# A change to a kernel

A Trainium2 kernel in Tile for eight cores. Each change is traced through the code before it is run; then its result is given, and at the end why.

## The inputs

From the reference program:

~~~python
kernel_name = 'mk_metaformer_d1_conv_nhwc384_1a5eb8'
_drawn_inputs = setup_float32
def setup_float32(seed: int = 0):
    np.random.seed(seed)
    _w = jnp.asarray
    def _rec_inputs():
        import jax
        import jax.numpy as jnp
        _gk = jax.random.key(0)
        x = -0.0005963 + 1.001 * jax.random.normal(jax.random.fold_in(_gk, 1), (8, 32, 32, 384), jnp.float32)
        return x
    x = _rec_inputs()
    def _L0_conv_setup():
        import jax, jax.numpy as jnp
        import numpy as np
        B, H, W, DIM = (8, 32, 32, 384)
        HEAD_DIM = 32
        NUM_HEADS = DIM // HEAD_DIM
        ATTN_DIM = NUM_HEADS * HEAD_DIM
        GP_NUM = 20
        key = jax.random.key(0)
        k1, k2, k3, k4 = jax.random.split(key, 4)
        x = jax.random.normal(k1, (B, H, W, DIM), dtype=jnp.float32)
        W_qkv = jax.random.normal(k2, (DIM, 3 * ATTN_DIM), dtype=jnp.float32) * DIM ** (-0.5)
        gp_w = jax.random.normal(k3, (GP_NUM, DIM), dtype=jnp.float32) * DIM ** (-0.5)
        t_param = jnp.ones((1,), dtype=jnp.float32)
        W_proj = jax.random.normal(k4, (ATTN_DIM, DIM), dtype=jnp.float32) * ATTN_DIM ** (-0.5)
        return {'x': x, 'W_qkv': W_qkv, 'gp_w': gp_w, 't_param': t_param, 'W_proj': W_proj}
    _L0_conv_all = _L0_conv_setup()
    _L0_conv_in = {k: v for k, v in _L0_conv_all.items() if k in ('W_qkv', 'gp_w', 't_param', 'W_proj', )}
    del _L0_conv_all
    def _L0_ffn_setup():
        import jax, jax.numpy as jnp
        import numpy as np
        D_MODEL = 384
        D_FF = 1536
        key = jax.random.key(0)
        k_x, k1, k2, k3, k4 = jax.random.split(key, 5)
        std = 0.02
        return {'x': jax.random.normal(k_x, (16, 2048, D_MODEL), dtype=jnp.float32), 'c_fc_1': std * jax.random.normal(k1, (1536, 32), dtype=jnp.float32), 'c_fc_2': std * jax.random.normal(k2, (1, 12), dtype=jnp.float32), 'c_proj_1': std * jax.random.normal(k3, (32, 1536), dtype=jnp.float32), 'c_proj_2': std * jax.random.normal(k4, (12, 1), dtype=jnp.float32)}
    _L0_ffn_all = _L0_ffn_setup()
    _L0_ffn_in = {k: v for k, v in _L0_ffn_all.items() if k in ('c_fc_1', 'c_fc_2', 'c_proj_1', 'c_proj_2', )}
    del _L0_ffn_all
    return {
        "x": x,
        "L0_conv_W_qkv": _L0_conv_in["W_qkv"],
        "L0_conv_gp_w": _L0_conv_in["gp_w"],
        "L0_conv_t_param": _L0_conv_in["t_param"],
        "L0_conv_W_proj": _L0_conv_in["W_proj"],
        "L0_ffn_c_fc_1": _L0_ffn_in["c_fc_1"],
        "L0_ffn_c_fc_2": _L0_ffn_in["c_fc_2"],
        "L0_ffn_c_proj_1": _L0_ffn_in["c_proj_1"],
        "L0_ffn_c_proj_2": _L0_ffn_in["c_proj_2"],
    }
def setup_float32(seed=0):
    import zlib
    import numpy as np
    out = dict(_drawn_inputs(seed))
    spreads = {}
    factors = {'L0_conv_gp_w': 8.0,
     'L0_ffn_c_fc_1': 8.0,
     'L0_ffn_c_fc_2': 8.0,
     'L0_ffn_c_proj_1': 8.0,
     'L0_ffn_c_proj_2': 8.0}
    for name, (base, spread) in spreads.items():
        noise = np.random.default_rng([zlib.crc32(name.encode()), seed]).standard_normal(out[name].shape)
        drawn = base * np.exp(spread * noise) if base else spread * noise
        out[name] = jnp.asarray(drawn.astype(out[name].dtype))
    for name, factor in factors.items():
        out[name] = (out[name] * factor).astype(out[name].dtype)
    return out
def setup_inputs():
    return {k: jnp.asarray(v).astype(jnp.bfloat16) for k, v in setup_float32(0).items()}
~~~

## The kernel

This version passes the check below.

~~~python
from concourse import mybir
from concourse.masks import make_identity
from concourse.replica_groups import get_cc_xor_peer_info
BF = mybir.dt.bfloat16
F32 = mybir.dt.float32
AF = mybir.ActivationFunctionType
ALU = mybir.AluOpType
AX = mybir.AxisListType
NH = 12
NT = 8
GP = 20
SCALE = 32.0 ** -0.5
LEAD0 = 12
LEAD = 15
EARLY = 10
SEQ = [0, 2, 1, 3, 4, 6, 5, 7, 8, 10, 9, 11]
NDUP = 4
def input_shard_spec():
    return {"x": (("core_a", "core_b", "hbm"), None, None, None)}
def kernel(tc, ins, outs):
    nc = tc.nc
    x = ins["x"]
    out = outs[0]
    with tc.sbuf_pool(name="sb", bufs=1) as sb, tc.psum_pool(name="ps", bufs=2) as ps, \
            tc.sbuf_pool(name="wk", bufs=2) as wk:
        epool_cm = tc.sbuf_pool(name="ep", bufs=1)
        ep = epool_cm.__enter__()
        def pst(tag, dt=F32):
            n = 1024 if tag == "g" else 512
            return ps.tile([128, n if dt == F32 else 2 * n], dt, name="ps_" + tag, tag=tag,
                           bufs=2 if tag in "sg" else 1)
        xsb = sb.tile([128, NT, 416], BF, name="xsb")
        xv = x[0].rearrange("h w c -> (h w) c").rearrange("(t p) c -> p t c", p=128)
        tp = sb.tile([128, 1], BF, name="tp")
        wx = sb.tile([128, 3, 1184], BF, name="wx")
        gpin = sb.tile([GP, NH, 32], BF, name="gpin")
        wpx = sb.tile([128, NH, 416], BF, name="wpx")
        f1 = sb.tile([128, 12, 32], BF, name="f1")
        p1 = sb.tile([32, 1536], BF, name="p1")
        c2 = sb.tile([32, 12], BF, name="c2")
        c2p = sb.tile([128, 12], BF, name="c2p")
        for t2 in range(4):
            eng = nc.sync if t2 % 2 == 0 else nc.scalar
            eng.dma_start(out=xsb[:, 2 * t2:2 * t2 + 2, 0:384], in_=xv[:, 2 * t2:2 * t2 + 2, :])
        nc.scalar.dma_start(out=tp[:], in_=ins["L0_conv_t_param"][:].unsqueeze(0).broadcast_to([128, 1]))
        nc.sync.dma_start(out=wx[:, :, 0:1152], in_=ins["L0_conv_W_qkv"].rearrange("(k p) c -> p k c", p=128))
        nc.scalar.dma_start(out=gpin[:], in_=ins["L0_conv_gp_w"][:, :].flatten().rearrange("(h g d) -> g h d", h=NH, g=GP))
        nc.sync.dma_start(out=c2[:], in_=ins["L0_ffn_c_fc_2"][:, :].broadcast_to([32, 12]))
        nc.sync.dma_start(out=c2p[:], in_=ins["L0_ffn_c_proj_2"].rearrange("e o -> o e").broadcast_to([128, 12]))
        for q in range(4):
            nc.sync.dma_start(out=wpx[32 * q:32 * q + 32, :, 0:384],
                              in_=ins["L0_conv_W_proj"].rearrange("(h d) c -> d h c", d=32))
        nc.sync.dma_start(out=f1[:], in_=ins["L0_ffn_c_fc_1"].rearrange("(i p) j -> p i j", p=128))
        nc.sync.dma_start(out=p1[:], in_=ins["L0_ffn_c_proj_1"][:, :])
        ident = sb.tile([128, 128], BF, name="ident")
        make_identity(nc, ident[:])
        mhalf = sb.tile([128, 4], F32, name="mhalf")
        nc.gpsimd.memset(mhalf[:], -0.5)
        ones = sb.tile([128, 64], BF, name="ones")
        nc.vector.memset(ones[:], 1.0)
        bd = sb.tile([128, 3, 4, GP], BF, name="bd")
        nc.vector.memset(bd[:], 0.0)
        gwt = sb.tile([128, NT, NH, 32], BF, name="gwt")
        nc.gpsimd.memset(gwt[:, :, :, GP:32], 0.0)
        gwzt = ep.tile([128, 2, 2, NT, 4, 32], BF, name="gwzt")
        nc.gpsimd.memset(gwzt[:], 0.0)
        tf = sb.tile([128, 4], F32, name="tf")
        nc.vector.tensor_scalar(tf[:, 0:1], tp[:], -1.0, None, ALU.mult)
        nc.vector.tensor_tensor(tf[:, 1:2], tp[:], tf[:, 0:1], ALU.min)
        nc.scalar.activation(tf[:, 1:2], tf[:, 1:2], AF.Exp)
        nc.scalar.activation(tf[:, 1:2], tf[:, 1:2], AF.Ln, bias=1.0)
        nc.scalar.activation(tf[:, 3:4], tf[:, 1:2], AF.Exp)
        nc.vector.tensor_scalar(tf[:, 0:1], tp[:], 0.0, None, ALU.max)
        nc.vector.tensor_tensor(tf[:, 2:3], tf[:, 0:1], tf[:, 1:2], ALU.add)
        rt = sb.tile([128, 1], F32, name="rt")
        nc.vector.reciprocal(rt[:], tf[:, 2:3])
        mv = sb.tile([128, NT, 2], F32, name="mv")
        rstd = sb.tile([128, NT], F32, name="rstd")
        std = sb.tile([128, NT], F32, name="std")
        xh = sb.tile([128, NT, 384], BF, name="xh")
        for t in range(NT):
            st = wk.tile([128, 6], F32, name="st", bufs=4)
            nc.vector.bn_stats(st[:], xsb[:, t, 0:384])
            nc.vector.bn_aggr(mv[:, t, :], st[:])
            if t % 4 == 3:
                a = slice(t - 3, t + 1)
                nc.gpsimd.tensor_scalar(rstd[:, a], mv[:, a, 1], 1e-6, None, ALU.add)
                nc.gpsimd.tensor_tensor(rstd[:, a], rstd[:, a], mhalf[:, 0:4], ALU.pow)
                for u in range(t - 3, t + 1):
                    nc.vector.tensor_scalar(xh[:, u, :], xsb[:, u, 0:384], mv[:, u, 0:1], rstd[:, u:u + 1],
                                            ALU.subtract, ALU.mult)
        nc.vector.reciprocal(std[:], rstd[:])
        xT = sb.tile([128, 3, 1024], BF, name="xT")
        for kc in range(3):
            p = pst(["s", "s", "z"][kc], BF)
            for t in range(NT):
                nc.tensor.transpose(p[:, t * 128:(t + 1) * 128], xh[:, t, kc * 128:(kc + 1) * 128], ident[:])
            if kc == 1:
                nc.scalar.copy(xT[:, kc, :], p[:])
            else:
                nc.vector.tensor_copy(xT[:, kc, :], p[:])
        pg = pst("p", BF)
        for Q in range(3):
            nc.tensor.transpose(pg[:, Q * 32:Q * 32 + GP], gpin[:, 4 * Q:4 * Q + 4, :].rearrange("g h d -> g (h d)"),
                                ident[0:GP, 0:GP])
        for j in range(4):
            r = slice(32 * j, 32 * j + 32)
            nc.vector.tensor_copy(bd[r, :, j, :], pg[r, 0:96].rearrange("p (q g) -> p q g", q=3)[:, :, 0:GP])
        qkT = sb.tile([128, 3328], F32, name="qkT", tag="big", bufs=1)
        qkv_ = qkT[:].bitcast(BF)[:, 0:6144].rearrange("p (q w n) -> p q w n", q=3, w=2)
        qkR = ep.tile([128, 3, 2, 1024], BF, name="qkR")
        def rot_qk(Q):
            for a, b in ((0, 64), (64, 0)):
                nc.sync.dma_start(out=qkR[a:a + 64, Q, :, :], in_=qkv_[b:b + 64, Q, :, :])
        def qk_half(Q, w, half, tag, eng, p=None, po=0):
            if p is None:
                p = pst(tag)
            for kc in range(3):
                nc.tensor.matmul(p[:, po:po + 512], lhsT=wx[:, kc, w * 384 + Q * 128:w * 384 + Q * 128 + 128],
                                 rhs=xT[:, kc, half * 512:half * 512 + 512], start=(kc == 0), stop=(kc == 2))
            d = qkv_[:, Q, w, half * 512:half * 512 + 512]
            if eng == "a":
                nc.scalar.copy(d, p[:, po:po + 512])
            else:
                nc.vector.tensor_copy(d, p[:, po:po + 512])
        E = {}
        Z = {}
        GT = {}
        GZ = {}
        D = {}
        PVP = {}
        VV = {}
        rz = sb.tile([128, NH, NT], F32, name="rz")
        gwT = sb.tile([128, 3, 1024], BF, name="gwT")
        gwR = ep.tile([128, 3, 1024], BF, name="gwR")
        vsb = sb.tile([128, NT, 384], BF, name="vsb")
        outT = sb.tile([128, NH, 256], BF, name="outT")
        def s_half(h, mt, half):
            Q, j = divmod(SEQ[h], 4)
            src = qkv_
            if half == 0:
                E[h, mt] = ep.tile([128, 1024], BF, name="E", tag="E", bufs=27)
            elif h > 0 or mt >= NDUP:
                j = (j + 2) % 4
                src = qkR
            r = slice(32 * j, 32 * j + 32)
            p = pst("s")
            nc.tensor.matmul(p[:], lhsT=src[r, Q, 1, mt * 128:mt * 128 + 128],
                             rhs=src[r, Q, 0, half * 512:half * 512 + 512], start=True, stop=True)
            nc.scalar.activation(E[h, mt][:, half * 512:half * 512 + 512], p[:], AF.Exp, scale=SCALE)
        def z_part(h, mt):
            if mt == 0:
                Z[h] = pst("z")
            for nt in range(NT):
                nc.tensor.matmul(Z[h][:, nt * 64:nt * 64 + 64], lhsT=E[h, mt][:, nt * 128:nt * 128 + 128], rhs=ones[:],
                                 start=(mt == 0 and nt == 0), stop=(mt == NT - 1), skip_group_check=True)
        def gz_buf(h):
            return gwzt[:, SEQ[h] % 2, (h // 4 * 2 + h % 2) % 2]
        def z_rec(h):
            hd = SEQ[h]
            a = hd % 2
            nc.vector.reciprocal(rz[:, h, :], Z[h][:].rearrange("p (t c) -> p t c", c=64)[:, :, 0])
            gz = gz_buf(h)
            for k in (a, a + 2):
                nc.gpsimd.tensor_tensor(gz[:, :, k, 0:GP], gwt[:, :, hd, 0:GP],
                                        rz[:, h, :].unsqueeze(2).to_broadcast([128, NT, GP]), ALU.mult)
        def z_tr(h):
            p = pst("s", BF)
            gz = gz_buf(h)
            for nt in range(NT):
                nc.tensor.transpose(p[:, nt * 128:nt * 128 + 128], gz[:, nt, :, :].rearrange("p k g -> p (k g)"), ident[:])
            GT[h] = ep.tile([128, 1024], BF, name="gzT", bufs=2)
            nc.scalar.copy(GT[h][:], p[:])
        def g_half(h, mt, half):
            Q, j = divmod(SEQ[h], 4)
            src = gwT
            if half == 0:
                GZ[h, mt] = pst("g")
            else:
                j = (j + 2) % 4
                src = gwR
            r = slice(32 * j, 32 * j + GP)
            nc.tensor.matmul(GZ[h, mt][:, half * 512:half * 512 + 512], lhsT=src[r, Q, mt * 128:mt * 128 + 128],
                             rhs=GT[h][r, half * 512:half * 512 + 512], start=True, stop=True)
        def ttr(h, mt):
            if mt == 0:
                D[h] = wk.tile([128, NT], F32, name="D", bufs=3)
            e = E[h, mt]
            nc.vector.tensor_tensor_reduce(out=e[:], in0=GZ[h, mt][:], in1=e[:], scale=1.0, scalar=1e-8, op0=ALU.mult,
                                           op1=ALU.add, accum_out=D[h][:, mt:mt + 1])
        def vprep(h, a, b):
            rd = wk.tile([128, NT], F32, name="rd", bufs=3)
            n = b - a
            nc.vector.reciprocal(rd[:, 0:n], D[h][:, a:b])
            vv = wk.tile([128, 4, 32], BF, name="vv", bufs=3)
            nc.gpsimd.tensor_tensor(vv[:, 0:n, :], vsb[:, a:b, 32 * SEQ[h]:32 * SEQ[h] + 32],
                                    rd[:, 0:n].unsqueeze(2).to_broadcast([128, n, 32]), ALU.mult)
            for m in range(a, b):
                VV[h, m] = vv[:, m - a, :]
        def pv(h, mt):
            if mt == 0:
                PVP[h] = pst("p")
            for q in range(4):
                nc.tensor.matmul(PVP[h][32 * q:32 * q + 32, 0:256], lhsT=VV[h, mt],
                                 rhs=E[h, mt][:, q * 256:q * 256 + 256], start=(mt == 0), stop=(mt == NT - 1),
                                 tile_position=(0, 32 * q), skip_group_check=True)
        def pv_evac(h):
            nc.scalar.copy(outT[:, SEQ[h], :], PVP[h][:, 0:256])
        LGE = {}
        def lg_part(Q, half, p=None, po=0):
            if p is None:
                p = pst("s")
            for u in range(4):
                t = 4 * half + u
                nc.tensor.matmul(p[:, po + u * 80:po + u * 80 + 80], lhsT=qkv_[:, Q, 0, t * 128:t * 128 + 128],
                                 rhs=bd[:, Q, :, :].rearrange("p j g -> p (j g)"), start=True, stop=True,
                                 skip_group_check=True)
            lg = wk.tile([128, 16, GP], BF, name="lge")
            nc.scalar.activation(lg[:].rearrange("p a g -> p (a g)"), p[:, po:po + 320], AF.Exp, scale=rt[:])
            LGE[Q, half] = lg
        gsum = sb.tile([128, 3, 2, 16], F32, name="gsum")
        def lg_norm(Q, half):
            lg = LGE[Q, half]
            s = gsum[:, Q, half, :]
            nc.vector.reduce_sum(s, lg[:], axis=AX.X)
            nc.vector.reciprocal(s, s)
            nc.gpsimd.tensor_tensor(gwt[:, 4 * half:4 * half + 4, 4 * Q:4 * Q + 4, 0:GP],
                                    lg[:].rearrange("p (t j) g -> p t j g", t=4),
                                    s.rearrange("p (t j) -> p t j", t=4).unsqueeze(3).to_broadcast([128, 4, 4, GP]), ALU.mult)
        def lg_tr(Q, eng):
            p = pst("s", BF)
            for t in range(NT):
                nc.tensor.transpose(p[:, t * 128:t * 128 + 128],
                                    gwt[:, t, 4 * Q:4 * Q + 4, :].rearrange("p j g -> p (j g)"), ident[:])
            if eng == "a":
                nc.scalar.copy(gwT[:, Q, :], p[:])
            else:
                nc.vector.tensor_copy(gwT[:, Q, :], p[:])
            for a, b in ((0, 64), (64, 0)):
                nc.sync.dma_start(out=gwR[a:a + 64, Q, :], in_=gwT[b:b + 64, Q, :])
        K1 = sb.tile([32, 32, 12], BF, name="K1")
        K2 = sb.tile([128, 32, 12], BF, name="K2")
        cs = sb.tile([32, 1], F32, name="cs")
        nc.gpsimd.affine_select(out=K1[:], in_=c2[:].unsqueeze(1).to_broadcast([32, 32, 12]), pattern=[[-1, 32], [0, 12]],
                                compare_op=ALU.is_equal, fill=0.0, base=0, channel_multiplier=1)
        def make_m():
            nc.vector.reduce_sum(cs[:], c2[:], axis=AX.X)
            nc.vector.tensor_scalar(cs[:], cs[:], 1.0 / 384.0, None, ALU.mult)
            nc.vector.tensor_scalar(K1[:], K1[:], cs[:], None, ALU.subtract)
            pm = pst("p", BF)
            for kc in range(3):
                nc.tensor.transpose(pm[:, kc * 32:kc * 32 + 32],
                                    K1[:].rearrange("p j e -> p (j e)")[:, kc * 128:kc * 128 + 128], ident[0:32, 0:32])
            nc.vector.tensor_copy(wx[:, :, 1152:1184], pm[:, 0:96].rearrange("p (k j) -> p k j", k=3))
        p = pst("g")
        qk_half(0, 0, 0, None, "a", p, 0)
        qk_half(0, 0, 1, None, "v", p, 512)
        p = pst("g")
        qk_half(0, 1, 0, None, "a", p, 0)
        qk_half(0, 1, 1, None, "v", p, 512)
        rot_qk(0)
        make_m()
        def e_full(e):
            h, mt = divmod(e, NT)
            s_half(h, mt, 0)
            s_half(h, mt, 1)
            if e >= 1:
                z_part(*divmod(e - 1, NT))
        for e in range(0, 5):
            e_full(e)
        lgp = pst("g")
        for half in range(2):
            lg_part(0, half, lgp, 512 * half)
        for half in range(2):
            lg_norm(0, half)
        for t2 in range(4):
            p = pst("g")
            for u in range(2):
                t = 2 * t2 + u
                for kc in range(3):
                    nc.tensor.matmul(p[:, u * 512:u * 512 + 416], lhsT=xT[:, kc, t * 128:t * 128 + 128],
                                     rhs=wx[:, kc, 768:1184], start=(kc == 0), stop=(kc == 2))
            pv3 = p[:].rearrange("p (u c) -> p u c", u=2)
            nc.vector.tensor_copy(vsb[:, 2 * t2:2 * t2 + 2, :], pv3[:, :, 0:384])
            for u in range(2):
                t = 2 * t2 + u
                nc.vector.tensor_scalar(xsb[:, t, 384:416], pv3[:, u, 384:416], std[:, t:t + 1], None, ALU.mult)
            if t2 == 0:
                lg_tr(0, "v")
            e_full(5 + t2)
        z_rec(0)
        e_full(9)
        z_tr(0)
        for e in range(10, LEAD0):
            e_full(e)
        f1T = sb.tile([64, 6, 128], BF, name="f1T")
        p1T = sb.tile([128, 12, 32], BF, name="p1T")
        WPT = wk.tile([128, 3, 384], BF, name="wpT", bufs=1)
        def x_f1():
            p = pst("s", BF)
            for k in range(6):
                nc.tensor.transpose(p[0:64, k * 128:k * 128 + 128], f1[:, 2 * k:2 * k + 2, :].rearrange("p i j -> p (i j)"),
                                    ident[:])
            nc.scalar.copy(f1T[:].rearrange("p k i -> p (k i)"), p[0:64, 0:768])
        def x_p1():
            p = pst("s", BF)
            for i in range(12):
                nc.tensor.transpose(p[:, i * 32:i * 32 + 32], p1[:, i * 128:i * 128 + 128], ident[0:32, 0:32])
            nc.scalar.copy(p1T[:].rearrange("p i j -> p (i j)"), p[:, 0:384])
        def x_wpt(kc):
            p = pst("s", BF)
            for h in range(NH):
                nc.tensor.transpose(p[:, h * 32:h * 32 + 32], wpx[0:32, h, kc * 128:kc * 128 + 128], ident[0:32, 0:32])
            nc.scalar.copy(WPT[:, kc, :], p[:, 0:384])
        WPP = {}
        def x_wpm(part):
            if part == 0:
                WPP["p"] = pst("s")
            p = WPP["p"]
            for h in range(6 * part, 6 * part + 6):
                for kc in range(3):
                    for q in range(4):
                        nc.tensor.matmul(p[32 * q:32 * q + 32, h * 32:h * 32 + 32], lhsT=WPT[:, kc, 32 * h:32 * h + 32],
                                         rhs=wx[:, kc, 1152:1184], start=(h == 0 and kc == 0), stop=(kc == 2),
                                         tile_position=(0, 32 * q), skip_group_check=True)
            if part == 1:
                nc.scalar.copy(wpx[:, :, 384:416], p[:, 0:384].rearrange("p (h j) -> p h j", h=NH))
        def x_k2():
            for r in range(4):
                rr = slice(32 * r, 32 * r + 32)
                nc.gpsimd.affine_select(out=K2[rr], in_=c2p[rr].unsqueeze(1).to_broadcast([32, 32, 12]),
                                        pattern=[[-1, 32], [0, 12]], compare_op=ALU.is_equal, fill=0.0, base=0,
                                        channel_multiplier=1)
        dummy = sb.tile([128, 1], F32, name="dummy")
        t32 = {}
        def x_gelu_table():
            nc.scalar.activation(dummy[:], tf[:, 3:4], AF.Gelu)
        PA = {}
        def x_proj(pair, part):
            ts = [(0, 2), (4, 6), (1, 3), (5, 7)][pair]
            if not t32:
                t32["t"] = sb.tile([128, 3328], F32, name="t32", tag="big", bufs=1)
            if part == 0:
                for t in ts:
                    PA[t] = pst("s")
            for h in range(5 * part, 5 * part + 5):
                for t in ts:
                    q = t // 2
                    nc.tensor.matmul(PA[t][:, 0:416], lhsT=outT[32 * q:32 * q + 32, SEQ[h], (t % 2) * 128:(t % 2) * 128 + 128],
                                     rhs=wpx[32 * q:32 * q + 32, SEQ[h], :], start=(h == 0), stop=False, skip_group_check=True)
            if part == 1:
                for t in ts:
                    nc.tensor.matmul(PA[t][:, 0:416], lhsT=ident[:], rhs=xsb[:, t, :], start=False, stop=True,
                                     skip_group_check=True)
                    nc.scalar.copy(t32["t"][:, t * 416:t * 416 + 416], PA[t][:, 0:416])
        extras = {}
        def add(s, f, *a):
            extras.setdefault(s, []).append((f, a))
        sidx = 2
        for w in range(2):
            for half in range(2):
                add(sidx, qk_half, 1, w, half, "s", "a")
                sidx += 2
        add(9, rot_qk, 1)
        add(10, lg_part, 1, 0)
        add(11, lg_part, 1, 1)
        add(12, lg_norm, 1, 0)
        add(13, lg_norm, 1, 1)
        add(16, lg_tr, 1, "v")
        sidx = 20
        for w in range(2):
            for half in range(2):
                add(sidx, qk_half, 2, w, half, "s", "a")
                sidx += 3
        add(33, rot_qk, 2)
        add(34, lg_part, 2, 0)
        add(35, lg_part, 2, 1)
        add(36, lg_norm, 2, 0)
        add(37, lg_norm, 2, 1)
        add(41, lg_tr, 2, "v")
        add(44, x_k2)
        add(49, x_f1)
        add(51, x_p1)
        add(57, x_wpt, 0)
        add(59, x_wpt, 1)
        add(61, x_wpt, 2)
        add(65, x_wpm, 0)
        add(65, x_wpm, 1)
        add(84, x_gelu_table)
        for pair in range(4):
            add(87 + 2 * pair, x_proj, pair, 0)
            add(88 + 2 * pair, x_proj, pair, 1)
        NS = NH * NT
        emitted = LEAD0
        zdone = LEAD0 - 2
        zfree = 0
        later = {}
        def at(s, f, *a):
            later.setdefault(s, []).append((f, a))
        with tc.manual_schedule():
            for s in range(NS + 3):
                want = min(NS, LEAD0 + s + 1 + min(LEAD - LEAD0, (s + 1) // 2))
                es = list(range(emitted, want))
                emitted = max(emitted, want)
                if s < NS:
                    h, mt = divmod(s, NT)
                    for half in range(2):
                        if es:
                            s_half(*divmod(es[0], NT), half)
                        g_half(h, mt, half)
                    for e in es[1:]:
                        for half in range(2):
                            s_half(*divmod(e, NT), half)
                    ttr(h, mt)
                    last = h == NH - 1
                    if mt == 3:
                        at(s + 1, vprep, h, 0, 4)
                        for m, d in ((0, 4), (1, 4), (2, 5), (3, 6)):
                            at(s + d - last, pv, h, m)
                    if mt == 7 and not last:
                        at(s + 1, vprep, h, 4, 8)
                        for m in range(4):
                            at(s + 3 + m, pv, h, 4 + m)
                        at(s + 6, pv_evac, h)
                    if last and mt in (5, 7):
                        at(s, vprep, h, mt - 1, mt + 1)
                        for m in (mt - 1, mt):
                            at(s + 2, pv, h, m)
                        if mt == 7:
                            at(s + 2, pv_evac, h)
                n = 0
                lim = emitted - 3 if emitted < NS else NS - 1
                while zdone < min(lim, NS - 1) and n < 2:
                    zh, zm = divmod(zdone + 1, NT)
                    if zm < 4 and (zdone + 1 > lim - 4 + zm or s < zfree) and emitted < NS:
                        break
                    zdone += 1
                    n += 1
                    z_part(zh, zm)
                    if zm == NT - 1:
                        at(s, z_rec, zh)
                        at(s + 3, z_tr, zh)
                        zfree = s + 3
                for f, a in later.pop(s, []):
                    f(*a)
                for f, a in extras.pop(s, []):
                    f(*a)
        assert not later and not extras, (later, extras)
        epool_cm.__exit__(None, None, None)
        tl = tc.sbuf_pool(name="tl", bufs=1)
        tl_ = tl.__enter__()
        tt = t32["t"]
        mv2 = sb.tile([128, NT, 2], F32, name="mv2")
        rs2 = sb.tile([128, NT], F32, name="rs2")
        yb = sb.tile([128, NT, 2, 32], BF, name="yb")
        yT = sb.tile([64, 1024], BF, name="yT")
        zT = sb.tile([128, 1024], BF, name="zT")
        osb = xh
        outg = tl_.tile([128, 8, NT, 384], BF, name="outg")
        def t_proj(c):
            pp = []
            for t in (2 * c, 2 * c + 1):
                q = t // 2
                p = pst("s")
                for h in range(EARLY, NH):
                    nc.tensor.matmul(p[:, 0:416], lhsT=outT[32 * q:32 * q + 32, SEQ[h], (t % 2) * 128:(t % 2) * 128 + 128],
                                     rhs=wpx[32 * q:32 * q + 32, SEQ[h], :], start=(h == EARLY), stop=(h == NH - 1))
                tv = tt[:, t * 416:t * 416 + 416]
                nc.vector.tensor_tensor(tv, p[:, 0:416], tv, ALU.add)
                st = wk.tile([128, 6], F32, name="st", bufs=4)
                nc.vector.bn_stats(st[:], tv[:, 0:384])
                nc.vector.bn_aggr(mv2[:, t, :], st[:])
            a = slice(2 * c, 2 * c + 2)
            nc.gpsimd.tensor_scalar(rs2[:, a], mv2[:, a, 1], 1e-5, None, ALU.add)
            nc.gpsimd.tensor_tensor(rs2[:, a], rs2[:, a], mhalf[:, 0:2], ALU.pow)
            py = pst("z", BF)
            for t in (2 * c, 2 * c + 1):
                nc.vector.tensor_scalar(yb[:, t, :, :], tt[:, t * 416 + 384:t * 416 + 416].unsqueeze(1).to_broadcast([128, 2, 32]),
                                        rs2[:, t:t + 1], None, ALU.mult)
                nc.tensor.transpose(py[0:64, (t % 2) * 128:(t % 2) * 128 + 128], yb[:, t, :, :].rearrange("p r j -> p (r j)"),
                                    ident[:])
            nc.vector.tensor_copy(yT[:, c * 256:c * 256 + 256], py[0:64, 0:256])
        def t_ffn(c):
            cc_ = slice(c * 256, c * 256 + 256)
            pz = pst("p")
            for u in range(3):
                p = pst("g")
                for b in range(2):
                    for r in range(2):
                        nc.tensor.matmul(p[:, r * 512 + b * 256:r * 512 + b * 256 + 256],
                                         lhsT=f1T[32 * r:32 * r + 32, 2 * u + b, :], rhs=yT[32 * r:32 * r + 32, cc_],
                                         start=True, stop=True, skip_group_check=True)
                hT = wk.tile([128, 2, 2, 256], BF, name="hT", bufs=3)
                nc.scalar.activation(hT[:].rearrange("p r b n -> p (r b n)"), p[:], AF.Gelu)
                for r in range(2):
                    for b in range(2):
                        w = 2 * r + b
                        nc.tensor.matmul(pz[32 * w:32 * w + 32, 0:256], lhsT=p1T[:, 2 * (2 * u + b) + r, :], rhs=hT[:, r, b, :],
                                         start=(u == 0), stop=(u == 2), tile_position=(0, 32 * w), skip_group_check=True)
            nc.vector.tensor_copy(zT[:, cc_], pz[:, 0:256])
            for t in (2 * c, 2 * c + 1):
                po = pst("s")
                nc.tensor.matmul(po[:, 0:384], lhsT=zT[:, t * 128:t * 128 + 128], rhs=K2[:].rearrange("p j e -> p (j e)"),
                                 start=True, stop=True)
                nc.vector.tensor_tensor(osb[:, t, :], po[:, 0:384], tt[:, t * 416:t * 416 + 384], ALU.add)
        for c in range(4):
            t_proj(c)
        for c in range(4):
            t_ffn(c)
        ov = out.rearrange("b h w c -> b (h w) c").rearrange("b (t p) c -> b p t c", p=128)
        with tc.collective(replica_groups=[list(range(8))], shared_outs=[outg[:]], sems=4) as cc:
            for arm in tc.SwitchCoreId([mybir.EngineType.Pool, mybir.EngineType.SP]):
                rank = arm.logical % 8
                if rank == 0:
                    cc.wait_entry_barrier(synchronizes=[])
                    for c in range(4):
                        ts = slice(2 * c, 2 * c + 2)
                        inc = 0
                        for r in range(1, 8):
                            me = get_cc_xor_peer_info(arm.logical ^ r, r, node_id_4=arm.node_id_4)
                            inc += bin(me.peer_dma_mask).count("1")
                        cc.wait_inc(cc.sems[c], inc, acquire=[outg[:, r, ts, :] for r in range(1, 8)])
                        nc.sync.dma_start(out=ov[0, :, ts, :], in_=osb[:, ts, :])
                        for r in range(1, 8):
                            nc.sync.dma_start(out=ov[r, :, ts, :], in_=outg[:, r, ts, :])
                else:
                    peer = get_cc_xor_peer_info(arm.logical, rank, node_id_4=arm.node_id_4)
                    for c in range(4):
                        ts = slice(2 * c, 2 * c + 2)
                        cc.remote_dma(outg[:, rank, ts, :], osb[:, ts, :], remote_sem=cc.sems[c], pid=peer.peer_pid,
                                      routing_id=peer.peer_routing_id, dma_engine_mask=peer.peer_dma_mask)
        tl.__exit__(None, None, None)
~~~

## The check

Each version is built for the chip and then run in the instruction-level simulator with its race detector on. The run must end, and the outputs must be finite and agree with the reference within bounds. A version can fail by a data race, a semaphore race, a deadlock, NaN or inf, wrong values, a read of memory that it has not written, or a refusal by the build. The simulator fills memory that was never written with NaN and refuses most reads of bytes that still belong to an earlier tile. Tile gives a tile its slot at its first write; tiles of one tag take their slots in the order in which the code first writes them, while other ready work may be reordered; a deadlock over slots is found when the kernel is built.

## Change 1, to the kernel above

~~~diff
--- before.py
+++ after.py
@@ -11,7 +11,8 @@
 GP = 20
 SCALE = 32.0 ** -0.5
 LEAD0 = 12
-LEAD = 15
+LEAD = 16
+PVLAG = 10
 EARLY = 10
 SEQ = [0, 2, 1, 3, 4, 6, 5, 7, 8, 10, 9, 11]
 NDUP = 4
@@ -28,7 +29,7 @@
         def pst(tag, dt=F32):
             n = 1024 if tag == "g" else 512
             return ps.tile([128, n if dt == F32 else 2 * n], dt, name="ps_" + tag, tag=tag,
-                           bufs=2 if tag in "sg" else 1)
+                           bufs=2)
         xsb = sb.tile([128, NT, 416], BF, name="xsb")
         xv = x[0].rearrange("h w c -> (h w) c").rearrange("(t p) c -> p t c", p=128)
         tp = sb.tile([128, 1], BF, name="tp")
@@ -56,7 +57,7 @@
         make_identity(nc, ident[:])
         mhalf = sb.tile([128, 4], F32, name="mhalf")
         nc.gpsimd.memset(mhalf[:], -0.5)
-        ones = sb.tile([128, 64], BF, name="ones")
+        ones = sb.tile([128, 32], BF, name="ones")
         nc.vector.memset(ones[:], 1.0)
         bd = sb.tile([128, 3, 4, GP], BF, name="bd")
         nc.vector.memset(bd[:], 0.0)
@@ -99,7 +100,7 @@
                 nc.scalar.copy(xT[:, kc, :], p[:])
             else:
                 nc.vector.tensor_copy(xT[:, kc, :], p[:])
-        pg = pst("p", BF)
+        pg = pst("z", BF)
         for Q in range(3):
             nc.tensor.transpose(pg[:, Q * 32:Q * 32 + GP], gpin[:, 4 * Q:4 * Q + 4, :].rearrange("g h d -> g (h d)"),
                                 ident[0:GP, 0:GP])
@@ -139,7 +140,7 @@
             Q, j = divmod(SEQ[h], 4)
             src = qkv_
             if half == 0:
-                E[h, mt] = ep.tile([128, 1024], BF, name="E", tag="E", bufs=27)
+                E[h, mt] = ep.tile([128, 1024], BF, name="E", tag="E", bufs=29)
             elif h > 0 or mt >= NDUP:
                 j = (j + 2) % 4
                 src = qkR
@@ -148,18 +149,22 @@
             nc.tensor.matmul(p[:], lhsT=src[r, Q, 1, mt * 128:mt * 128 + 128],
                              rhs=src[r, Q, 0, half * 512:half * 512 + 512], start=True, stop=True)
             nc.scalar.activation(E[h, mt][:, half * 512:half * 512 + 512], p[:], AF.Exp, scale=SCALE)
+        ZP = {}
+        def zp_bank(w):
+            if w not in ZP:
+                ZP[w] = pst("z")
+            return ZP[w]
         def z_part(h, mt):
-            if mt == 0:
-                Z[h] = pst("z")
+            z = zp_bank(h - 3)
             for nt in range(NT):
-                nc.tensor.matmul(Z[h][:, nt * 64:nt * 64 + 64], lhsT=E[h, mt][:, nt * 128:nt * 128 + 128], rhs=ones[:],
+                nc.tensor.matmul(z[:, 256 + nt * 32:288 + nt * 32], lhsT=E[h, mt][:, nt * 128:nt * 128 + 128], rhs=ones[:],
                                  start=(mt == 0 and nt == 0), stop=(mt == NT - 1), skip_group_check=True)
         def gz_buf(h):
             return gwzt[:, SEQ[h] % 2, (h // 4 * 2 + h % 2) % 2]
         def z_rec(h):
             hd = SEQ[h]
             a = hd % 2
-            nc.vector.reciprocal(rz[:, h, :], Z[h][:].rearrange("p (t c) -> p t c", c=64)[:, :, 0])
+            nc.vector.reciprocal(rz[:, h, :], zp_bank(h - 3)[:, 256:512].rearrange("p (t c) -> p t c", c=32)[:, :, 0])
             gz = gz_buf(h)
             for k in (a, a + 2):
                 nc.gpsimd.tensor_tensor(gz[:, :, k, 0:GP], gwt[:, :, hd, 0:GP],
@@ -198,14 +203,13 @@
             for m in range(a, b):
                 VV[h, m] = vv[:, m - a, :]
         def pv(h, mt):
-            if mt == 0:
-                PVP[h] = pst("p")
+            z = zp_bank(h)
             for q in range(4):
-                nc.tensor.matmul(PVP[h][32 * q:32 * q + 32, 0:256], lhsT=VV[h, mt],
-                                 rhs=E[h, mt][:, q * 256:q * 256 + 256], start=(mt == 0), stop=(mt == NT - 1),
+                nc.tensor.matmul(z[32 * q:32 * q + 32, 0:256], lhsT=VV[h, mt],
+                                 rhs=E[h, mt][:, q * 256:q * 256 + 256], start=(mt == 0 and h + 3 >= NH), stop=(mt == NT - 1),
                                  tile_position=(0, 32 * q), skip_group_check=True)
         def pv_evac(h):
-            nc.scalar.copy(outT[:, SEQ[h], :], PVP[h][:, 0:256])
+            nc.scalar.copy(outT[:, SEQ[h], :], zp_bank(h)[:, 0:256])
         LGE = {}
         def lg_part(Q, half, p=None, po=0):
             if p is None:
@@ -247,7 +251,7 @@
             nc.vector.reduce_sum(cs[:], c2[:], axis=AX.X)
             nc.vector.tensor_scalar(cs[:], cs[:], 1.0 / 384.0, None, ALU.mult)
             nc.vector.tensor_scalar(K1[:], K1[:], cs[:], None, ALU.subtract)
-            pm = pst("p", BF)
+            pm = pst("z", BF)
             for kc in range(3):
                 nc.tensor.transpose(pm[:, kc * 32:kc * 32 + 32],
                                     K1[:].rearrange("p j e -> p (j e)")[:, kc * 128:kc * 128 + 128], ident[0:32, 0:32])
@@ -413,34 +417,30 @@
                             s_half(*divmod(e, NT), half)
                     ttr(h, mt)
                     last = h == NH - 1
-                    if mt == 3:
-                        at(s + 1, vprep, h, 0, 4)
-                        for m, d in ((0, 4), (1, 4), (2, 5), (3, 6)):
-                            at(s + d - last, pv, h, m)
+                    lag = PVLAG if h <= NH - 4 else 6
+                    if mt in (3, 7) and not (last and mt == 7):
+                        at(s + 1, vprep, h, mt - 3, mt + 1)
+                        for m in range(4):
+                            if last:
+                                at(s + 2 + m // 2, pv, h, m)
+                            else:
+                                at(s + lag - 3 + m, pv, h, mt - 3 + m)
                     if mt == 7 and not last:
-                        at(s + 1, vprep, h, 4, 8)
-                        for m in range(4):
-                            at(s + 3 + m, pv, h, 4 + m)
-                        at(s + 6, pv_evac, h)
+                        at(s + lag, pv_evac, h)
                     if last and mt in (5, 7):
                         at(s, vprep, h, mt - 1, mt + 1)
                         for m in (mt - 1, mt):
                             at(s + 2, pv, h, m)
                         if mt == 7:
                             at(s + 2, pv_evac, h)
-                n = 0
-                lim = emitted - 3 if emitted < NS else NS - 1
-                while zdone < min(lim, NS - 1) and n < 2:
-                    zh, zm = divmod(zdone + 1, NT)
-                    if zm < 4 and (zdone + 1 > lim - 4 + zm or s < zfree) and emitted < NS:
-                        break
+                lim = emitted - 3 if emitted < NS else s + LEAD - 2
+                while zdone < min(lim, s + LEAD - 2, NS - 1):
                     zdone += 1
-                    n += 1
+                    zh, zm = divmod(zdone, NT)
                     z_part(zh, zm)
                     if zm == NT - 1:
                         at(s, z_rec, zh)
                         at(s + 3, z_tr, zh)
-                        zfree = s + 3
                 for f, a in later.pop(s, []):
                     f(*a)
                 for f, a in extras.pop(s, []):
@@ -482,7 +482,7 @@
             nc.vector.tensor_copy(yT[:, c * 256:c * 256 + 256], py[0:64, 0:256])
         def t_ffn(c):
             cc_ = slice(c * 256, c * 256 + 256)
-            pz = pst("p")
+            pz = pst("z")
             for u in range(3):
                 p = pst("g")
                 for b in range(2):
~~~

### Trace

1. The diff in order.
   - `LEAD` 15→16, new `PVLAG = 10`.
   - `pst` gives every tag 2 slots.
   - `ones` becomes 32 wide.
   - `pg` and `pm` move from tag "p" to "z".
   - E `bufs` 27→29.
   - New `ZP`/`zp_bank`: Z of head w+3 takes columns 256:512 and PV of head w takes columns 0:256 of one bank.
   - `z_part`, `z_rec`, `pv`, `pv_evac` are re-indexed, and `pv` has `start` only for h >= 9.
   - PV is scheduled by `lag`.
   - The Z loop loses its two-per-step limit and `zfree`.
   - `pz` moves to "z".

2. PSUM space. Tag "s" takes 2 banks, "g" 2 slots of 4 KiB = 4 banks, "z" 2 banks: 8 in all. Every `pst("p")` is replaced (`pg`, `pm`, PV, `pz`), so no ninth bank exists. The sum is exact and fits.

3. SBUF. E grows by 4096 bytes.
   - `sb` is near 89.5 KB, counting `qkT` 13312, `wpx` 9984, `wx` 7104, `xsb` 6656, six tiles of 6144 and the small ones.
   - `wk` is near 10.8 KB.
   - `ep` is 8192 + 12288 + 59392 + 4096 + 6144 = 90112.
   - The total is about 190 KB, below the roughly 208 KiB usable. `outg` (49152) follows `ep`. There is room.

4. Shapes. With nt = 7, `z[:, 256 + nt * 32:288 + nt * 32]` is 480:512. `z_rec` views 256:512 as 8 groups of 32 and takes column 0. `ones` is [128, 32], so N = 32 matches. The full width of `ones` is written by its memset.

5. Does the Z loop deliver each part in time?
   - `emitted` is `12 + s + 1 + min(4, (s + 1) // 2)`: 13 at s=0, 15 at s=1, 18 at s=3, 24 at s=7, then s+17.
   - `lim` is `emitted - 3`: 10, 12, 15, 21, then s+14.
   - `zdone` starts at 10, matching the part issued by `e_full(11)`.
   - In steady state part e is issued at step e-14. At s=79 `emitted` is 96 and `lim` becomes s+14 = 93; part 95 goes at s=81, and its E was written at s=79.
   - `ttr` overwrites E[e] at step e, always after Z has read it.

6. Can PV without `start` add to stale data? The matmul with `start=(mt == 0 and nt == 0)` has 128 output partitions. The Trainium skill, in the PSUM page, says such a matmul clears the written bits of the whole 2 KiB bank over the quadrants it writes, so columns 0:256 are clear in all four quadrants. A later write without the flag overwrites there and then accumulates. The question is whether that Z matmul always precedes the first PV. For head h, `pv(h, 0)` is at 8h+3+10-3 = 8h+10. Z of head h+3 begins with e = 8h+24, at step 8h+10. Within a step the Z loop stands before `later.pop`, so Z comes first.
   - h=0: e=24 at s=10 (`lim` = 27-3 = 24), PV at 10.
   - h=4: both at 42.
   - h=8: e=88 at 74, PV at 74.

   The margin is zero steps but the order is fixed by the text, inside `manual_schedule`, and both are TensorE instructions, whose matmuls complete in program order. For h = 9, 10, 11 no Z shares the bank, and `start` at mt=0 on each quadrant clears it.

7. Could a second `start` clear PV bits midway? Z uses it once per bank, before any PV there. For h >= 9 each q has its own quadrant. No second clear exists.

8. Slots of tag "z", in first-write order: xT's third transpose, `pg`, `pm`, ZP[-3], ZP[-2], and so on.
   - `pm` needs the xT copy and ZP[-3] needs the `bd` copies; both are earlier in the text.
   - ZP[-1] begins at s=4 after `z_rec(0)`. ZP[0] begins at s=10 and needs `z_rec(1)`, at s=3.
   - ZP[w] ends at 8w+17 (`pv_evac(w)` and `z_rec(w+3)`); ZP[w+2] begins at 8w+26.
   - ZP[9] begins at 78, with ZP[7] ended at 73. ZP[10] begins at 86, with ZP[8] ended at 81. ZP[11] begins at 93, with ZP[9] ended at 85.
   - In the tail `py` and `pz` follow in order, after evacuations at 93 and 97.

   Every release precedes its reuse, so no cycle over slots forms.

9. Sharing of a bank by engines. At step 8w+17 TensorE issues the last Z part and `pv(w, 7)`, then ACT runs `pv_evac`, then VectorE runs `z_rec`, which was appended last. ACT and DVE read one bank at disjoint columns, which the PSUM page calls a collision if simultaneous. They are accesses of one tile, and Tile serializes any same-bank pair of two engines within a tensor. Nothing else reads the bank before. Both matmul kinds use all 128 rows, so no two row tiles meet.

10. E slots. Part e is first written at step e-16 in steady state and last read by `pv` at e+10: mt 0..3 gives 8h+10+m, mt 4..7 gives 8h+14+m. The tile 29 later is first written at step e+13, after the last read. Lag 6 only frees earlier.

11. `vv` has 3 slots. `vprep(h,0,4)` at 8h+4 is read until 8h+13; the third later allocation is at 8h+16. `vprep(h,4,8)` at 8h+8 is read until 8h+17, reused at 8h+20. At the change of lag, `vprep(10,0,4)` at 84 reuses (8, second half), read until 81. In the last head, preparations at 92, 93 and 95 reuse tiles last read at 85, 89 and 93. `pv(11,0..3)` falls at 93 and 94, 4 and 5 at 95, 6 and 7 at 97, each after its `vprep`. All eight mt are covered once; the evacuation at 97 follows.

12. Other readers of moved work.
   - `z_tr(h)` is at 8h-4 before `g_half(h, 0)` at 8h; GT's slot from h-2 is last read at 8h-9. `z_tr(11)` at 84 comes before x_proj holds both "s" banks at 87.
   - `z_rec(4)` at 25 follows `lg_norm` at 12 and 13; head 4's E begins at s=16, after `rot_qk` at 9; head 8's at 48, after 33.
   - `x_proj` part 1 at 88 reads heads 5..9; `pv_evac(9)` is at 85.
   - `t32` is first written at 88; the last score read of `qkT` is at 79. `later` is empty by s=98.

13. Forecast: the riskiest new access is `pv` without `start` in a bank shared with Z, closed by the Z matmul issued in the same step ahead of `later.pop`. The second is the shared-bank read by ACT and DVE, closed by Tile's same-bank ordering. Slots, space and schedule all close, so a pass is expected.

Verdict before the run: it passes the check (chance of passing: 88 in 100).

### Result

The version passed the check.

## Why change 1 passed

A near version read memory that it had not written, or went out of bounds:

~~~text
concourse.bass_interp.WorkerFailure: Worker process crashed during simulation: 1 (exit code 1), 2 (exit code 1), 3 (exit code 1), 4 (exit code 1), 5 (exit code 1), 6 (exit code 1), 7 (exit code 1), 8 (exit code 1)
Worker 1 raised RuntimeError: Attempt to read data for sbuf tensor outT_241 (id: 42) accessed memory that's uninitialized
(The other workers' errors are in this exception's `raised`, and on stderr.)
~~~

From that version to this one:

~~~diff
--- before.py
+++ after.py
@@ -418,4 +418,5 @@
                     ttr(h, mt)
                     last = h == NH - 1
+                    lag = PVLAG if h <= NH - 4 else 6
                     if mt in (3, 7) and not (last and mt == 7):
                         at(s + 1, vprep, h, mt - 3, mt + 1)
@@ -424,7 +425,7 @@
                                 at(s + 2 + m // 2, pv, h, m)
                             else:
-                                at(s + PVLAG - 3 + m, pv, h, mt - 3 + m)
+                                at(s + lag - 3 + m, pv, h, mt - 3 + m)
                     if mt == 7 and not last:
-                        at(s + PVLAG, pv_evac, h)
+                        at(s + lag, pv_evac, h)
                     if last and mt in (5, 7):
                         at(s, vprep, h, mt - 1, mt + 1)
~~~

The place that could most easily break is the read of `outT` for head 9. `x_proj` part 1 of pair 0 is fixed by `add(88 + 2 * pair, ...)` at step 88 and reads `range(5, 10)`, so heads 5 to 9. Head 9 ends (mt 7) at step 79.

In the near version `at(s + PVLAG, pv_evac, h)` writes that column of `outT` at 79+10 = 89, one step after the read. Under `manual_schedule` the code places the read first, and the near run reports a read of uninitialized `outT_241`. The message names no reader; by the printed steps, part 1 of pair 0 at 88 is the only read of `outT` that the code places before its write.

Here `lag = PVLAG if h <= NH - 4 else 6` gives heads 9 and 10 a lag of 6, so `pv_evac(9)` falls at 85. Head 8, still at lag 10, is evacuated at 81. Head 10 is read only by `t_proj`, after the loop.

The kernel before the change had `at(s + 6, pv_evac, h)` for every head but the last, hence 85 too. The deciding rule comes from the message and the stated check: bytes must be written before they are read.

The shared "z" bank holds for its own reason: for heads 0 to 8 the Z matmul with `start` is issued in the step of `pv(h, 0)`, ahead of it, and the Trainium skill's PSUM page has it clear the whole bank's bits in all four quadrants. Heads 9 to 11 share their bank with no Z, and their own `pv` sets `start` at mt 0.

The trace in hindsight. The forecast was right. Step 12 decided it: `x_proj` part 1 at 88 reads heads 5 to 9, and `pv_evac(9)` is at 85. Both recount correctly (79+6 = 85). Step 13 instead ranked the flagless `pv` and the ACT/DVE bank sharing as the riskiest, and did not mention this three-step margin, the one the near version lost. One detail of step 12 is false: `z_tr(h)` is at 8h-4 only from head 2 on. Head 0's stands before the loop, and head 1's is at 6 (`z_rec(1)` at 3, plus 3), not 4. Step 6 is still ahead of `g_half(1, 0)` at 8, so the conclusion stands. The pass agrees with the same-step order of Z and `pv(h, 0)` in step 6 and the slot order in step 8, in the simulator; a run on a chip is not run.

To carry over. When a producer's delay in a hand-written step schedule is lengthened, compute its last write step for each head against readers fixed at absolute steps, such as `add(88, ...)`, and give the heads near the end their own delay if they would miss it.
